# Transformer layer with layer-normalized multi-head attention and gated mixture of experts

A Trainium2 kernel in raw Bass, and a series of changes to it. Each change is traced through the code, then its result is given.

The kernel normalizes 4 batches of 1024 tokens, then runs 32 attention steps, one per batch and head pair, of 16 score units each. A second part runs 8 chunks of 512 tokens through a second normalization, an encoder, a router that keeps the two best of 8 experts, the experts and a decoder. The tensor queue issues matmuls and transposes into PSUM, the scalar queue does exponentials, tanh and copies, the vector queue masks, scales and gates, the pool queue does side arithmetic on SBUF, and the sync queue moves data. Many buffers are views of tensors that an earlier phase has finished with. Explicit semaphores with cumulative counts order every hand-over between queues, and the first chunk's work is interleaved with the tail of the last attention step.

## The inputs

The reference program's inputs, by name, type and shape:

~~~text
L0_attn_resid_stream: float32 [4, 1024, 128]
L0_attn_attn_mask: int32 [2, 256]
L0_attn_W_q: float32 [16, 128, 64]
L0_attn_W_k: float32 [16, 128, 64]
L0_attn_W_v: float32 [16, 128, 64]
L0_attn_W_o: float32 [16, 64, 128]
L0_attn_b_q: float32 [16, 64]
L0_attn_b_k: float32 [16, 64]
L0_attn_b_v: float32 [16, 64]
L0_attn_b_o: float32 [128]
L0_attn_ln_w: float32 [128]
L0_attn_ln_b: float32 [128]
L0_ffn_enc_W: float32 [128, 256]
L0_ffn_enc_b: float32 [256]
L0_ffn_s2c_W: float32 [256, 64]
L0_ffn_s2c_b: float32 [64]
L0_ffn_rW1: float32 [64, 64]
L0_ffn_rb1: float32 [64]
L0_ffn_rW2: float32 [64, 8]
L0_ffn_rb2: float32 [8]
L0_ffn_We1: float32 [8, 64, 128]
L0_ffn_be1: float32 [8, 128]
L0_ffn_We2: float32 [8, 128, 64]
L0_ffn_be2: float32 [8, 64]
L0_ffn_c2s_W: float32 [64, 256]
L0_ffn_c2s_b: float32 [256]
L0_ffn_dec_W: float32 [256, 128]
L0_ffn_dec_b: float32 [128]
L0_ffn_ln_g: float32 [128]
L0_ffn_ln_b: float32 [128]
~~~

## The kernel

This version passes the check below. Parts that the changes do not touch are left out, as marked.

~~~python
from contextlib import ExitStack
import numpy as np
import concourse.bass as bass
from concourse import mybir
F32 = mybir.dt.float32
F32R = mybir.dt.float32r
ACT = mybir.ActivationFunctionType
ALU = mybir.AluOpType
AXIS_X = mybir.AxisListType.X
P = 128
B, S, D = 4, 1024, 128
NH, DH = 16, 64
HP = NH // 2
STEPS = B * HP
QT = S // P
UNITS = 2 * QT
NT = B * S // P
CH = 512
NC = B * S // CH
TC = CH // P
HID, M, E, EH = 256, 64, 8, 128
HB = HID // P
LOW = 32
EPS = 1e-5
GSTEPS = 14
BIG = 3.0e38
TURNS = 8 + 16
HALF_TURNS = TURNS // 2
def build_program(nc, a, out):
    with ExitStack() as ctx:
        def sb(name, shape, dt=F32):
            return ctx.enter_context(nc.sbuf_tensor(name, shape, dt))
        def sem(name):
            return ctx.enter_context(nc.semaphore(name))
        X = sb("X", [P, NT, D])
        xt_dram = nc.dram_tensor("xt_scratch", (P, B * S), F32, kind="Internal").ap()
        IDENT = sb("IDENT", [P, P])
        MASK = sb("MASK", [P, S])
        WO = sb("WO", [P, HP, D])
        WV = sb("WV", [P, NH, DH])
        BV = sb("BV", [P, NH * DH])
        BO = sb("BO", [P, D])
        BQK = sb("BQK", [P, NH])
        BQKS = [sb(f"BQKS{i}", [P, 2]) for i in range(2)]
        QKSCALE = sb("QKSCALE", [P, 1])
        LNW = sb("LNW", [P, 1])
        LNB = sb("LNB", [P, 1])
        EPST = sb("EPST", [P, 1])
        EPS4 = sb("EPS4", [P, 1])
        WQK = [sb(f"WQK{i}", [P, 2, P]) for i in range(2)]
        XTB = [sb(f"XTB{i}", [P, S]) for i in range(2)]
        RAW = sb("RAW", [P, 2, CH])
        RH = sb("RH", [P, 2, S], F32R)
        RL = sb("RL", [P, 2, S], F32R)
        QS = [sb(f"QS{i}", [P, 2, S], F32R) for i in range(2)]
        KH = [sb(f"KH{i}", [P, 2, S], F32R) for i in range(2)]
        KL = [sb(f"KL{i}", [P, 2, S], F32R) for i in range(2)]
        V = [sb(f"V{i}", [P, QT, P]) for i in range(2)]
        SSB = [sb(f"SSB{i}", [P, S]) for i in range(2)]
        PR = [sb(f"PR{i}", [P, S]) for i in range(4)]
        NM = sb("NM", [P, 2 * UNITS])
        L = sb("L", [P, 2 * UNITS])
        RCP = sb("RCP", [P, 2, 8])
        RX = [sb(f"RX{i}", [P, TC, 2, DH]) for i in range(2)]
        RSB = [sb(f"RSB{i}", [P, CH]) for i in range(2)]
        ZN = [sb(f"ZN{i}", [P, CH]) for i in range(2)]
        PT = [sb("PT0", [P, 2, 4, CH]), sb("PT1", [P, 2, 8, CH])]
        NST = PR[3][:, 0:6 * NT].rearrange("p (t c) -> p t c", c=6)
        NMV = PR[3][:, 6 * NT:8 * NT].rearrange("p (t c) -> p t c", c=2)
        NSD, NRS, NVAR, NSD2, NRS2, NSCALE = (PR[3][:, (8 + i) * NT:(9 + i) * NT] for i in range(6))
        NY = [SSB[b % 2][:, :].rearrange("p (t d) -> p t d", d=D) for b in range(B)]
        XST = [XTB[0][:, :], PR[0][:, :], PR[1][:, :], V[1][:, :, :].rearrange("p t d -> p (t d)")]
        LOWER = sb("LOWER", [P, E, E])
        WE1_RAW = XTB[0][:, :].rearrange("p (e h) -> p e h", e=E)
        W2 = XTB[1][:, 0:E * M].rearrange("p (e m) -> p e m", e=E)
        DECW = XTB[1][:, 512:768].rearrange("p (m d) -> p m d", m=HB)
        C2SW = XTB[1][:, 768:1024]
        wv = WV[:, :, :].rearrange("p h e -> p (h e)")
        ENCW = wv[:, 0:256]
        S2CW = wv[:, 256:512].rearrange("p (m c) -> p m c", m=HB)
        DECB = wv[:, 512:640]
        LNG = wv[:, 640:768]
        LNBB = wv[:, 768:896]
        RW1_RAW = wv[:, 896:1024]
        ENCB, S2CB, RB1 = BV[:, 0:2], BV[:, 2:3], BV[:, 3:4]
        RW2, RB2, BE1 = BV[:, 8:16], BV[:, 16:24], BV[:, 24:32]
# ... lines 87 to 90 left out
        SPREAD = KL[0][:, 0, :].rearrange("p (e m) -> p e m", e=E)
        GSTACK = KL[0][:, 1, P:P + CH]
        HIGH = KL[0][:, 0, :]
        HIGH1 = KL[0][:, 1, 0:P]
        ONES = BV[:, 128:256]
        FST = BV[:, 256:256 + 6 * NT].rearrange("p (t c) -> p t c", c=6)
        FMV = BV[:, 448:448 + 2 * NT].rearrange("p (t c) -> p t c", c=2)
        FSD, FRS = BV[:, 512:512 + NT], BV[:, 544:544 + NT]
        CH_ = [KH[0][:, i, 0:CH] for i in range(2)]
        CL_ = [KH[0][:, i, CH:S] for i in range(2)]
        tiled = lambda f: f.rearrange("p (t d) -> p t d", d=P)
        YF, YT = tiled(RAW[:, 0, :]), RAW[:, 1, :]
        ET = [RH[:, 0, i * CH:(i + 1) * CH].bitcast(F32) for i in range(2)]
        C32, T1 = (RH[:, 1, i * CH:(i + 1) * CH].bitcast(F32) for i in range(2))
        GP = tiled(RL[:, 0, 0:CH].bitcast(F32))
        small = lambda i, n=TC * E: RL[:, 0, CH + i:CH + i + n].bitcast(F32)
        twice = lambda x: x[:, :, 0:2 * LOW].rearrange("p t (r e) -> p t r e", r=2)[:, :, :, 0:E]
        per = lambda x: x.rearrange("p (t e) -> p t e", e=E)
        LG, LM, EX, PB, RK, G1 = (per(small(32 * i)) for i in range(6))
        MX, SUM, RSUM, GS, RG = (small(192 + 4 * i, TC) for i in range(5))
        GR, EQ = (RL[:, 1, 256 * i:256 * i + TC * E * E].bitcast(F32).rearrange("p (t e f) -> p t e f", e=E, f=E) for i in range(2))
        F = [PT[1][:, i // 8, i % 8, :] for i in range(11)]
        H, GH, O, SMT = F[0:2], F[2:6], F[6], F[7:9]
        DT, DD = tiled(F[10]), tiled(PT[0][:, 0, 0, :])
        NRM, PRO, OUT = tiled(SSB[0][:, 0:CH]), tiled(SSB[0][:, CH:S]), tiled(SSB[1][:, 0:CH])
        ST2, MV2, SD2, RS2 = (sb("ST2", [P, TC, 6]), sb("MV2", [P, TC, 2]), sb("SD2", [P, TC]), sb("RS2", [P, TC]))
        SP_ = [ctx.enter_context(nc.psum_tensor(f"SPS{i}", [P, S], F32)) for i in range(2)]
        TB = [ctx.enter_context(nc.psum_tensor(f"TB{i}", [P, CH], F32)) for i in range(2)]
        Z = ctx.enter_context(nc.psum_tensor("Z", [P, CH], F32))
        MB = ctx.enter_context(nc.psum_tensor("MB", [P, CH], F32))
        GB = [SP_[0][:, 0:CH], SP_[0][:, CH:S]]
        A0, A1 = SP_[1][:, 0:CH], SP_[1][:, CH:S]
        const_loaded = sem("const_loaded"); bqk_loaded = sem("bqk_loaded")
        x_loaded = [sem(f"x_loaded{b}") for b in range(B)]
        scale_set = sem("scale_set")
        mask_step = sem("mask_step")
        pool_const = sem("pool_const")
        ln_loaded = sem("ln_loaded")
        ln_stats = sem("ln_stats"); ln_aggr = sem("ln_aggr"); ln_sd = sem("ln_sd"); ln_step = sem("ln_step")
        ln_y = sem("ln_y")
        xt_turned = sem("xt_turned"); xt_ready = sem("xt_ready"); bo_added = sem("bo_added")
        xt_stored = [sem(f"xt_stored{b}") for b in range(B)]
        staged = [sem(f"staged{i}") for i in range(2)]
        qks_ready = [sem(f"qks_ready{i}") for i in range(2)]
        qks_first = [sem(f"qks_first{c}") for c in range(2)]
        qk_filled = sem("qk_filled"); qk_evac = sem("qk_evac")
# ... lines 137 to 142 left out
        r_filled = sem("r_filled"); r_evac = sem("r_evac")
        out_filled = sem("out_filled"); out_evac = sem("out_evac")
        f_loaded = sem("f_loaded"); f_high = sem("f_high"); f_weights = sem("f_weights"); zeroed = sem("zeroed")
        f_sums = sem("f_sums"); f_biases = sem("f_biases")
# ... lines 147 to 150 left out
        f_r1 = sem("f_r1"); f_t1 = sem("f_t1"); f_lg = sem("f_lg"); gate_step = sem("gate_step"); f_ex = sem("f_ex")
        f_gates = sem("f_gates"); f_gt = sem("f_gt"); f_ghigh = sem("f_ghigh"); f_glow = sem("f_glow"); f_spread = sem("f_spread")
        f_h = sem("f_h"); f_g = sem("f_g"); f_relu = sem("f_relu"); f_gh = sem("f_gh"); f_w2 = sem("f_w2"); f_o = sem("f_o")
        f_c2s = sem("f_c2s"); f_smt = sem("f_smt"); f_dec = sem("f_dec")
        f_d = sem("f_d"); f_dt = sem("f_dt")
        g_stats = sem("g_stats"); g_aggr = sem("g_aggr"); g_sd = sem("g_sd"); g_rs = sem("g_rs"); g_y = sem("g_y")
        nrm_free = sem("nrm_free"); f_shifted = sem("f_shifted"); f_out = sem("f_out"); stored = sem("stored")
        lower_set = sem("lower_set")
        def wait(eng, s, value):
            if not isinstance(value, int) or value > 0:
                eng.wait_ge(s, value)
        block = ctx.enter_context(nc.Block())
        def each_step(eng, body):
            body(0, 0, 0, True, False)
            with eng.Fori(0, STEPS // 2 - 1) as j:
                body(j * 2 + 1, j, 1, False, False)
                body(j * 2 + 2, j + 1, 0, False, False)
            body(STEPS - 1, STEPS // 2 - 1, 1, False, True)
        FNORM = (slice(0, NT - QT), slice(NT - QT, NT))
        NORM_TILES = (slice(0, QT), slice(QT, NT))
        ZN0 = 1
        ZA, ZB = 4, 9
        VALUES_0 = {15: (0, 1)}
        PREV_VALUES = {0: [(0, (2, 3))], 4: [(1, (0, 1, 2))], 7: [(1, (3, 4, 5))], 10: [(1, (6, 7))]}
        def turns_of(n):
            t = n // 2
            if n < 8:
                return [(n, 0, t + 1)]
            return [(8 + 2 * (n - 8), 0, 4), (9 + 2 * (n - 8), 4, t - 3)]
        def each_chunk(eng, body):
            body(0, 0, True, False)
            with eng.Fori(0, NC // 2 - 1) as j:
                body(j * 2 + 1, 1, False, False)
                body(j * 2 + 2, 0, False, False)
            body(NC - 1, 1, False, True)
        def spread_count(par, half):
            return (half + (1 if par else 0)) * 96
        def staged_count(par, half):
            return (half + 1) * 64 - (32 if par == 0 else 0)
        FFN_LOADS = 27
        def stage(sp, it, par):
# ... lines 192 to 204 left out
        def spread_pairs(par):
            lo, hi = slice(0, DH), slice(DH, P)
            return ((QS[par][lo], RH[lo]), (QS[par][hi], RL[lo]),
                    (KH[par][lo], RH[hi]), (KH[par][hi], RH[hi]),
                    (KL[par][lo], RL[hi]), (KL[par][hi], RL[hi]))
        @block.sync
        def _(sp):
            x_tiles = a["x"].rearrange("b (t p) d -> p (b t) d", p=P)
            def load_x(b):
                sp.dma_start(X[:, b * QT:(b + 1) * QT, :], x_tiles[:, b * QT:(b + 1) * QT, :]).then_inc(x_loaded[b], 16)
            load_x(0)
            sp.dma_start(LNW[:, :], a["ln_w"].rearrange("(d o) -> d o", o=1)).then_inc(ln_loaded, 16)
# ... lines 217 to 227 left out
            def store_xt(b):
                sp.wait_ge(xt_ready, 2 * b + 2)
                sp.dma_start(xt_dram[:, b * S:(b + 1) * S], XST[b]).then_inc(xt_stored[b], 16)
# ... lines 231 to 248 left out
            each_step(sp, body)
            sp.wait_ge(v_filled, STEPS * 2)
            sp.wait_ge(v_evac, STEPS * 2)
            sp.wait_ge(staged[0], staged_count(0, STEPS // 2))
            sp.wait_ge(zeroed, 1)
            col = lambda x: x.rearrange("(o p) -> p o", o=1)
# ... lines 255 to 274 left out
            def store(c):
                sp.wait_ge(f_out, c + 1)
                sp.dma_start(out_tiles[:, bass.ds(c * TC, TC), :], OUT).then_inc(stored, 16)
# ... lines 278 to 280 left out
        def expand(gp, it, g):
            gp.wait_ge(rcp_done, it * 2 + g + 1)
            wait(gp, r_filled, it * 2 + (1 if g else -1))
            gp.nop(nofuse=True)
            gp.tensor_copy(RX[g][:, :, :, :], RCP[:, g, :].rearrange("p (t h) -> p t h", h=2).unsqueeze(3).broadcast_to([P, TC, 2, DH])).then_inc(rx_ready, 1)
# ... lines 286 to 301 left out
        def _(gp):
# ... lines 303 to 318 left out
            for b in range(B):
                gp.wait_ge(ln_y, 2 * b + 2)
                gp.tensor_tensor(X[:, b * QT:(b + 1) * QT, :], X[:, b * QT:(b + 1) * QT, :],
                                 BO[:, :].unsqueeze(1).broadcast_to([P, QT, D]), ALU.add).then_inc(bo_added, 1)
            def body(it, half, par, first, last):
                if not last:
# ... lines 325 to 346 left out
            gp.tensor_tensor(SPREAD[0:2 * LOW], IDENT[0:2 * LOW, 0:E].unsqueeze(2).broadcast_to([2 * LOW, E, P]),
                             IDENT[0:2 * LOW, LOW:LOW + E].unsqueeze(2).broadcast_to([2 * LOW, E, P]), ALU.add).then_inc(f_spread, 1)
            gp.wait_ge(f_rs, 1)
            norm_in(0, 0)
            expand(gp, STEPS - 1, 1)
            norm_in(1, 1)
            gp.wait_ge(exp_done, STEPS * UNITS)
            gp.memset(PRO[:, 0, 0:1], 0.0).then_inc(nrm_free, 1)
            def chunk(c, par, first, last):
                if not last:
                    norm_in((c + 2) % NC, c + 2)
                if first:
                    gp.wait_ge(f_rs, 2)
                else:
                    finish(c - 1)
            each_chunk(gp, chunk)
            finish(NC - 1)
        def pe_qk(pe, par, s, bank=MB):
            h, c = s % 2, s // 2
            pe.matmul(bank[:, :], WQK[par][:, h, :], XTB[par][:, c * CH:(c + 1) * CH], start=True, stop=True).then_inc(qk_filled, 1)
        def pe_v(pe, it, par, s, bank=MB):
            for k in range(TC):
# ... lines 369 to 380 left out
        def pe_turn(pe, it, n):
            pe.wait_ge(exp_done, it * UNITS + n + 1)
            for idx, j0, nb in turns_of(n):
                wait(pe, t_copied_act if idx % 2 == 0 else t_copied_dve, it * HALF_TURNS + idx // 2)
                for k in range(nb):
                    last = pe.transpose(TB[idx % 2][:, k * P:(k + 1) * P], PR[n % 4][:, (j0 + k) * P:(j0 + k + 1) * P], IDENT[:, :])
                last.then_inc(t_filled, 1)
        def pe_values(pe, it, par, g, j):
            if j == 0:
                done = it * HALF_TURNS + (4 if g == 0 else HALF_TURNS)
                pe.wait_ge(t_copied_act, done)
                pe.wait_ge(t_copied_dve, done)
                pe.wait_ge(v_evac, (it + 1) * 2)
                wait(pe, zn_done, it * 2 + g)
            off = (j - g * TC) * P if j >= g * TC else 0
            nj = (g + 1) * TC
            for h in range(2):
                last = pe.matmul(Z[h * DH:(h + 1) * DH, off:CH], V[par][:, j, h * DH:(h + 1) * DH], PT[g][:, h, j, off:CH],
                                 start=(j == 0), stop=(j == nj - 1))
            if j == nj - 1:
                last.then_inc(pv_done, 1)
        def pe_spread_sums(pe, it, g):
            pe.wait_ge(rx_ready, it * 2 + g + 1)
            for i in range(TC):
                last = pe.transpose(MB[:, i * P:(i + 1) * P], RX[g][:, i, :, :].rearrange("p h e -> p (h e)"), IDENT[:, :])
            last.then_inc(r_filled, 1)
        def pe_out(pe, it, g):
            pe.wait_ge(zn_done, it * 2 + g + 1)
            for i in range(TC):
                last = pe.matmul(MB[:, i * P:(i + 1) * P], ZN[g][:, i * P:(i + 1) * P],
                                 WO[:, bass.ds(it % HP, 1), :].rearrange("p o d -> p (o d)"), start=True, stop=True)
            last.then_inc(out_filled, 1)
        def pe_slot(pe, it, half, par, first, last, n):
            if n == 0:
                pe.wait_ge(qks_first[0], 96) if first else pe.wait_ge(qks_ready[par], spread_count(par, half))
            if n == 8 and first:
                pe.wait_ge(qks_first[1], 96)
# ... lines 418 to 433 left out
            if n == 7 and not first:
                pe.wait_ge(out_evac, it * 2 - 1)
                pe_spread_sums(pe, it - 1, 1)
            if n == 12:
# ... lines 438 to 445 left out
            if n in (14, 15) and not last:
                if n == 14 and first:
                    pe.wait_ge(r_evac, 1)
                elif n == 14:
                    pe.wait_ge(out_evac, it * 2)
                else:
                    pe.wait_ge(v_evac, it * 2 + 3)
# ... lines 453 to 461 left out
            for j in VALUES_0.get(n, ()):
                pe_values(pe, it, par, 0, j)
        def pe_norm_turn(pe, k):
            pe.wait_ge(f_y, k + 1)
            wait(pe, f_t1, k)
            for i in range(TC):
                last = pe.transpose(A0[:, i * P:(i + 1) * P], YF[:, i, :], IDENT[:, :])
            last.then_inc(f_turned, 1)
        def pe_encode(pe, c):
            pe.wait_ge(f_yt, c + 1)
            wait(pe, gate_step, c * GSTEPS - GSTEPS + 1)
            for m, bank in ((0, A1), (1, A0)):
                pe.matmul(bank, ENCW[:, m * P:(m + 1) * P], YT, start=True, stop=True).then_inc(f_enc, 1)
        def pe_cont(pe, c):
            pe.wait_ge(f_et, c * 2 + 2)
            for m in range(HB):
                last = pe.matmul(A1, S2CW[:, m, :], ET[m], start=(m == 0), stop=(m == HB - 1))
            last.then_inc(f_s2c, 1)
        def pe_router(pe, c, par):
            pe.wait_ge(f_cl, c + 1)
            pe.matmul(A0, RW1, CH_[par], start=True, stop=False)
            pe.matmul(A0, RW1, CL_[par], start=False, stop=True).then_inc(f_r1, 1)
        def pe_logits(pe, c):
            pe.wait_ge(f_t1, c + 1)
            for k in range(TC):
                last = pe.matmul(A1[:, k * E:(k + 1) * E], T1[:, k * P:(k + 1) * P], RW2, start=True, stop=True)
            last.then_inc(f_lg, 1)
        def pe_gate_turn(pe, c):
            pe.wait_ge(f_gates, c + 1)
            wait(pe, f_gh, c * E - 1)
            for k in range(TC):
                last = pe.transpose(GB[0][:, k * P:(k + 1) * P], GP[:, k, :], IDENT[:, :])
            last.then_inc(f_gt, 1)
        def pe_hidden(pe, c, par, e):
            wait(pe, f_relu, c * E + e - 1)
            pe.matmul(TB[e % 2][:, :], WE1[:, e, :], CH_[par], start=True, stop=False)
            pe.matmul(TB[e % 2][:, :], WE1[:, e, :], CL_[par], start=False, stop=True).then_inc(f_h, 1)
        def pe_gates(pe, c, e):
            if e == 0:
                pe.wait_ge(f_glow, c + 1)
            wait(pe, f_gh, c * E + e - 1)
            pe.matmul(GB[e % 2], SPREAD[0:2 * LOW, e, :], GSTACK[0:2 * LOW], start=True, stop=True).then_inc(f_g, 1)
        def pe_experts(pe, c, p):
            pe.wait_ge(f_gh, c * E + 2 * p + 2)
            if p == 0:
                wait(pe, f_o, c)
            for e in (2 * p, 2 * p + 1):
                last = pe.matmul(Z[(e % 2) * M:(e % 2 + 1) * M, :], W2[:, e, :], GH[e % 4], start=(p == 0), stop=(e == E - 1))
            if p == E // 2 - 1:
                for be2 in (BE2H, BE2L):
                    last = pe.matmul(Z[0:M, :], be2[0:2 * LOW], GSTACK[0:2 * LOW], start=False, stop=be2 is BE2L)
            last.then_inc(f_w2, 1)
        def pe_c2s(pe, c, m, bank=MB):
            if m == 0:
                pe.wait_ge(f_o, c + 1)
            elif bank is MB:
                pe.wait_ge(f_smt, c * 2 + 1)
            pe.matmul(bank[:, :], C2SW[:, m * P:(m + 1) * P], O, start=True, stop=True).then_inc(f_c2s, 1)
        def pe_decode(pe, c):
            pe.wait_ge(f_smt, c * 2 + 2)
            for k in range(TC):
                for m in range(HB):
                    last = pe.matmul(MB[:, k * P:(k + 1) * P], SMT[m][:, k * P:(k + 1) * P], DECW[:, m, :], start=(m == 0), stop=(m == HB - 1))
            last.then_inc(f_dec, 1)
        @block.tensor
        def _(pe):
            pe.wait_ge(pool_const, 1)
            def turn_norm(b):
                for r in range(2):
# ... lines 531 to 533 left out
                    for k in range(r * TC, (r + 1) * TC):
                        last = pe.transpose(SP_[b % 2][:, k * P:(k + 1) * P], NY[b][:, k, :], IDENT[:, :])
                    last.then_inc(xt_turned, 1)
            turn_norm(0)
# ... lines 538 to 551 left out
            def body(it, half, par, first, last):
                for n in range(UNITS):
                    pe_slot(pe, it, half, par, first, last, n)
            each_step(pe, body)
            it, par = STEPS - 1, 1
            pe_turn(pe, it, UNITS - 3)
            pe_values(pe, it, par, 0, 2)
            pe_values(pe, it, par, 0, 3)
            pe.wait_ge(s_masked, STEPS * UNITS)
            pe.wait_ge(f_weights, 7)
            pe.matmul(GB[0][:, 0:D], ONES, DECW[:, 0, :], start=True, stop=False)
            pe.matmul(GB[0][:, 0:D], ONES, DECW[:, 1, :], start=False, stop=True)
            pe.matmul(GB[0][:, D:D + 8], S2CW[:, 0, :], ONES[:, 0:8], start=True, stop=False)
            pe.matmul(GB[0][:, D:D + 8], S2CW[:, 1, :], ONES[:, 0:8], start=False, stop=True).then_inc(f_sums, 1)
            pe_norm_turn(pe, 0)
            pe_turn(pe, it, UNITS - 2)
            pe_encode(pe, 0)
            pe_turn(pe, it, UNITS - 1)
            pe.wait_ge(r_evac, STEPS * 2 - 1)
            pe_out(pe, it, 0)
            for j in (0, 1):
                pe_values(pe, it, par, 1, j)
            pe_cont(pe, 0)
            for j in (2, 3, 4):
                pe_values(pe, it, par, 1, j)
            pe_router(pe, 0, 0)
            for j in (5, 6, 7):
                pe_values(pe, it, par, 1, j)
            pe_logits(pe, 0)
            pe.wait_ge(out_evac, STEPS * 2 - 1)
            pe_spread_sums(pe, STEPS - 1, 1)
            pe_norm_turn(pe, 1)
            pe.wait_ge(r_evac, STEPS * 2)
            pe_out(pe, it, 1)
            pe.wait_ge(t_copied_act, STEPS * HALF_TURNS)
            pe.wait_ge(t_copied_dve, STEPS * HALF_TURNS)
            pe.wait_ge(out_evac, STEPS * 2)
            pe.wait_ge(f_biases, 2)
            pe.wait_ge(f_spread, 1)
            def chunk(c, par, first, last):
                for e in (0, 1):
                    pe_hidden(pe, c, par, e)
                if not first:
                    pe_c2s(pe, c - 1, 0)
                pe_gate_turn(pe, c)
                if not last:
                    pe_encode(pe, c + 1)
                if not first:
                    pe_c2s(pe, c - 1, 1)
                for e in (0, 1):
                    pe_gates(pe, c, e)
                for e in (2, 3):
                    pe_hidden(pe, c, par, e)
                if not last:
                    pe_cont(pe, c + 1)
                for e in (2, 3):
                    pe_gates(pe, c, e)
                pe_experts(pe, c, 0)
                if not first:
                    pe_decode(pe, c - 1)
                for e in (4, 5):
                    pe_hidden(pe, c, par, e)
                if not last:
                    pe_router(pe, c + 1, 1 - par)
                for e in (4, 5):
                    pe_gates(pe, c, e)
                pe_experts(pe, c, 1)
                if not last:
                    pe_logits(pe, c + 1)
                for e in (6, 7):
                    pe_hidden(pe, c, par, e)
                for e in (6, 7):
                    pe_gates(pe, c, e)
                pe_experts(pe, c, 2)
                if not last:
                    pe_norm_turn(pe, c + 2)
                pe_experts(pe, c, 3)
            each_chunk(pe, chunk)
# ... lines 630 to 632 left out
        def copy_turn(eng, which, it, n):
            t, h = n // 2, n % 2
            g, tq = t // TC, t % TC
            for idx, j0, nb in turns_of(n):
                if idx % 2 == which:
                    eng.wait_ge(t_filled, it * TURNS + idx + 1)
                    dst = PT[g][:, h, j0:j0 + nb, tq * P:(tq + 1) * P]
                    src = TB[idx % 2][:, 0:nb * P].rearrange("p (j q) -> p j q", q=P)
                    if which == 0:
                        eng.activation(dst, src, ACT.Copy).then_inc(t_copied_act, 1)
                    else:
                        eng.tensor_copy(dst, src).then_inc(t_copied_dve, 1)
        def dve_reciprocal(v, it, g, par):
            v.wait_ge(exp_done, it * UNITS + 8 * g + 8)
            wait(v, rx_ready, it * 2 + (1 if g else -1))
            c0 = par * UNITS + g * 8
            v.reciprocal(RCP[:, g, :], L[:, c0:c0 + 8]).then_inc(rcp_done, 1)
        def dve_zn(v, it, g):
            v.wait_ge(pv_done, it * 2 + g + 1)
            v.wait_ge(r_evac, it * 2 + g + 1)
            v.tensor_tensor(ZN[g][:, :], Z[:, :], RSB[g][:, :], ALU.mult).then_inc(zn_done, 1)
        def dve_out(v, it, g):
            v.wait_ge(out_filled, it * 2 + g + 1)
            xs = X[:, bass.ds((it // HP) * QT + g * TC, TC), :]
            v.tensor_tensor(xs, xs, MB[:, :].rearrange("p (t d) -> p t d", d=D), ALU.add).then_inc(out_evac, 1)
        def dve_v(v, it, par, s, bank=MB):
            v.wait_ge(v_filled, it * 2 + s + 1)
# ... lines 660 to 674 left out
        def dve_biases(v):
            v.wait_ge(f_sums, 1)
            v.tensor_tensor(DECB, DECB, GB[0][:, 0:D], ALU.add).then_inc(f_biases, 1)
            v.tensor_tensor(S2CB, S2CB, GB[0][:, D:D + 1], ALU.add).then_inc(f_biases, 1)
        def f_norm_stats(v, tiles):
            for t in tiles:
                v.bn_stats(FST[:, t, :], X[:, t, :]).then_inc(f_stats, 1)
            for t in tiles:
                v.wait_ge(f_stats, t + 1)
                v.bn_aggr(FMV[:, t, :], FST[:, t, :]).then_inc(f_aggr, 1)
        def f_norm_scale(v, i):
            v.wait_ge(f_sd, i + 1)
            v.reciprocal(FRS[:, FNORM[i]], FSD[:, FNORM[i]]).then_inc(f_rs, 1)
        def dve_slot(v, it, half, par, first, last, n):
# ... lines 689 to 691 left out
            v.nop(nofuse=True)
            v.tensor_tensor_reduce(out=SSB[n % 2][:, 0:w], in0=SP_[n % 2][:, 0:w], in1=MASK[:, S - w:S], scale=1.0, scalar=BIG,
                                   op0=ALU.add, op1=ALU.min, accum_out=NM[:, par * UNITS + n:par * UNITS + n + 1]).then_inc(s_masked, 1)
            if not first:
                if n == ZN0:
                    dve_zn(v, it - 1, 0)
                if n == 1:
                    dve_reciprocal(v, it - 1, 1, 1 - par)
                if n == 5:
                    v.wait_ge(bo_added, B)
                    dve_out(v, it - 1, 0)
                if n == 11:
                    dve_zn(v, it - 1, 1)
                if n == 13:
                    dve_out(v, it - 1, 1)
            if n == 9:
                dve_reciprocal(v, it, 0, par)
# ... lines 709 to 712 left out
            if last and n == 0:
                v.wait_ge(v_evac, STEPS * 2)
                v.memset(BV[:, 0:P], 0.0).then_inc(zeroed, 1)
                v.memset(ONES, 1.0).then_inc(zeroed, 1)
# ... lines 717 to 723 left out
                copy_turn(v, 1, it, n - 3)
            elif not first:
                copy_turn(v, 1, it - 1, UNITS + n - 3)
            if last and 1 <= n <= 8:
                if n == 1:
                    v.wait_ge(out_evac, (STEPS - QT) * 2)
                f_norm_stats(v, range(3 * n - 3, 3 * n))
        def gates_1(v, c):
            v.wait_ge(f_lg, c + 1)
            s = c * GSTEPS
            v.tensor_tensor(LG, per(A1[:, 0:TC * E]), RB2.unsqueeze(1).broadcast_to([P, TC, E]), ALU.add).then_inc(gate_step, 1)
            v.wait_ge(gate_step, s + 1)
            v.tensor_reduce(MX, LG, AXIS_X, ALU.max).then_inc(gate_step, 1)
            v.wait_ge(gate_step, s + 2)
            v.tensor_tensor(LM, LG, MX.unsqueeze(2).broadcast_to([P, TC, E]), ALU.subtract).then_inc(gate_step, 1)
        def gates_2(v, c, beside):
            s = c * GSTEPS + 3
            over = lambda x: x.unsqueeze(2).broadcast_to([P, TC, E])
            first = PB.unsqueeze(3).broadcast_to([P, TC, E, E])
            other = PB.unsqueeze(2).broadcast_to([P, TC, E, E])
            def step(op, n):
                op.then_inc(gate_step, 1)
                if n in beside:
                    beside[n]()
                v.wait_ge(gate_step, s + n)
            v.wait_ge(f_ex, c + 1)
            step(v.tensor_reduce(SUM, EX, AXIS_X, ALU.add), 1)
            step(v.reciprocal(RSUM, SUM), 2)
            step(v.tensor_tensor(PB, EX, over(RSUM), ALU.mult), 3)
            step(v.tensor_tensor(EQ, other, first, ALU.is_equal), 4)
            step(v.tensor_tensor(EQ, EQ, LOWER[:, :, :].unsqueeze(1).broadcast_to([P, TC, E, E]), ALU.mult), 5)
            step(v.tensor_tensor(GR, other, first, ALU.is_gt), 6)
            step(v.tensor_tensor(GR, GR, EQ, ALU.add), 7)
            step(v.tensor_reduce(RK, GR, AXIS_X, ALU.add), 8)
            step(v.scalar_tensor_tensor(G1, RK, 1.5, PB, ALU.is_lt, ALU.mult), 9)
            step(v.tensor_reduce(GS, G1, AXIS_X, ALU.add), 10)
            step(v.reciprocal(RG, GS), 11)
            wait(v, f_gt, c)
            v.tensor_tensor(twice(GP), G1.unsqueeze(2).broadcast_to([P, TC, 2, E]),
                            RG.unsqueeze(2).unsqueeze(3).broadcast_to([P, TC, 2, E]), ALU.mult).then_inc(f_gates, 1)
        def dve_gates_low(v, c):
            low = slice(LOW, 2 * LOW)
            v.wait_ge(f_ghigh, c + 1)
            v.tensor_tensor(GSTACK[low], GB[0][low], GSTACK[low].bitcast(F32), ALU.subtract).then_inc(f_glow, 1)
        def dve_low(v, c, par):
            v.wait_ge(f_c32, c * 2 + 2)
            v.tensor_tensor(CL_[par], C32, CH_[par].bitcast(F32), ALU.subtract).then_inc(f_cl, 1)
        def dve_gate(v, c, e):
            v.wait_ge(f_relu, c * E + e + 1)
            v.wait_ge(f_g, c * E + e + 1)
            wait(v, f_w2, c * 4 + e // 2 - 1)
            v.tensor_tensor(GH[e % 4], H[e % 2], GB[e % 2], ALU.mult).then_inc(f_gh, 1)
        def dve_decoded(v, c):
            v.wait_ge(f_dec, c + 1)
            v.tensor_tensor(DD, tiled(MB[:, :]), DECB.unsqueeze(1).broadcast_to([P, TC, D]), ALU.add).then_inc(f_d, 1)
        def dve_out_stats(v, c):
            v.wait_ge(f_dt, c + 1)
            for k in range(TC):
                v.bn_stats(ST2[:, k, :], DT[:, k, :]).then_inc(g_stats, 1)
            for k in range(TC):
                v.wait_ge(g_stats, c * TC + k + 1)
                v.nop(nofuse=True)
                v.bn_aggr(MV2[:, k, :], ST2[:, k, :]).then_inc(g_aggr, 1)
# ... lines 787 to 795 left out
        def _(v):
# ... lines 797 to 800 left out
            def norm_stats(b):
                v.wait_ge(x_loaded[b], 16)
                for k in range(b * QT, (b + 1) * QT):
                    v.bn_stats(NST[:, k, :], X[:, k, :]).then_inc(ln_stats, 1)
                for k in range(b * QT, (b + 1) * QT):
                    v.wait_ge(ln_stats, k + 1)
                    v.bn_aggr(NMV[:, k, :], NST[:, k, :]).then_inc(ln_aggr, 1)
            def norm_scale(i, t):
                def step(op, n):
                    op.then_inc(ln_step, 1)
                    v.wait_ge(ln_step, i * 5 + n)
# ... lines 812 to 818 left out
            def norm_apply(b):
                if b >= 2:
                    v.wait_ge(xt_turned, 2 * (b - 1))
                for k in range(QT):
                    t = b * QT + k
                    op = v.tensor_scalar(NY[b][:, k, :], X[:, t, :], NMV[:, t, 0:1], NSCALE[:, t:t + 1], ALU.subtract, ALU.mult)
                    if k % TC == TC - 1:
                        op.then_inc(ln_y, 1)
# ... lines 827 to 839 left out
            def body(it, half, par, first, last):
                for n in range(UNITS):
                    dve_slot(v, it, half, par, first, last, n)
            each_step(v, body)
            it = STEPS - 1
            dve_zn(v, it, 0)
            for n in range(3):
                copy_turn(v, 1, it, UNITS + n - 3)
            dve_reciprocal(v, it, 1, 1)
            dve_out(v, it, 0)
            dve_biases(v)
            v.wait_ge(out_evac, STEPS * 2 - 1)
            f_norm_stats(v, range(NT - QT, NT - TC))
            v.wait_ge(zeroed, 3)
            dve_low(v, 0, 0)
            gates_1(v, 0)
            gates_2(v, 0, {ZA: lambda: dve_zn(v, it, 1), ZB: lambda: dve_out(v, it, 1)})
            def chunk(c, par, first, last):
                dve_gates_low(v, c)
                for e in range(4):
                    dve_gate(v, c, e)
                if not last:
                    dve_low(v, c + 1, 1 - par)
                if not first:
                    dve_decoded(v, c - 1)
                dve_gate(v, c, 4)
                dve_gate(v, c, 5)
                if first:
                    v.wait_ge(out_evac, STEPS * 2)
                    f_norm_stats(v, range(NT - TC, NT))
                else:
                    dve_out_stats(v, c - 1)
                if not last:
                    gates_1(v, c + 1)
                    gates_2(v, c + 1, {1: lambda: dve_gate(v, c, 6), 2: lambda: dve_gate(v, c, 7)})
                else:
                    dve_gate(v, c, 6)
                    dve_gate(v, c, 7)
                if first:
                    f_norm_scale(v, 1)
                else:
                    dve_out_norm(v, c - 1)
            each_chunk(v, chunk)
            dve_decoded(v, NC - 1)
            dve_out_stats(v, NC - 1)
            dve_out_norm(v, NC - 1)
        def act_qk(act, it, s, bias, bank=MB):
            h, c = s % 2, s // 2
            act.wait_ge(qk_filled, it * 4 + s + 1)
            wait(act, split_done, it * 4 + s - 1)
            act.activation(RAW[:, s % 2, :], bank[:, :], ACT.Identity, bias=bias[:, h:h + 1], scale=QKSCALE[:, 0:1]).then_inc(qk_evac, 1)
        def act_sums(act, it, g):
            act.wait_ge(r_filled, it * 2 + g + 1)
            wait(act, zn_done, it * 2 + (1 if g else -1))
            act.activation(RSB[g][:, :], MB[:, :], ACT.Copy).then_inc(r_evac, 1)
        def weight_halves(act, r):
            act.wait_ge(f_loaded, FFN_LOADS * 16)
            raw, high, stack = ((XTB[0][:, :], HIGH, QS[0][:, 0, :]), (RW1_RAW, HIGH1, RW1))[r // 2]
            if r % 2 == 0:
                act.activation(high, raw, ACT.Copy).then_inc(f_high, 1)
            else:
                act.activation(stack[0:M], raw[0:M], ACT.Copy).then_inc(f_high, 1)
        def f_deviations(act, i):
            act.wait_ge(f_aggr, FNORM[i].stop)
            act.activation(FSD[:, FNORM[i]], FMV[:, FNORM[i], 1], ACT.Sqrt, bias=EPST[:, 0:1]).then_inc(f_sd, 1)
        def act_slot(act, it, half, par, first, last, n):
            if n < 4 and not last:
                act_qk(act, it + 1, n, BQKS[1 - par])
            if n == 7 and not first:
                act_sums(act, it - 1, 1)
            if n == 12:
                act_sums(act, it, 0)
            if last and 9 <= n <= 11:
                weight_halves(act, n - 9)
# ... lines 914 to 926 left out
            elif not first:
                act.wait_ge(t_filled, (it - 1) * TURNS + turns_of(UNITS + n - 4)[-1][0] + 1)
            act.activation(PR[n % 4][:, 0:w], SSB[n % 2][:, 0:w], ACT.Exp, bias=NM[:, col:col + 1], scale=-1.0,
                           accum_out=L[:, col:col + 1]).then_inc(exp_done, 1)
        @block.scalar
        def _(act):
# ... lines 933 to 957 left out
            def body(it, half, par, first, last):
                for n in range(UNITS):
                    act_slot(act, it, half, par, first, last, n)
            each_step(act, body)
            it = STEPS - 1
            copy_turn(act, 0, it, UNITS - 3)
            def turned(k):
                act.wait_ge(f_turned, k + 1)
                act.activation(YT, A0, ACT.Copy).then_inc(f_yt, 1)
            def encoded(c):
                for m, bank in ((0, A1), (1, A0)):
                    act.wait_ge(f_enc, c * 2 + m + 1)
                    act.activation(ET[m], bank, ACT.Tanh, bias=ENCB[:, m:m + 1], scale=0.5).then_inc(f_et, 1)
            def cont(c, par):
                act.wait_ge(f_s2c, c + 1)
                wait(act, f_cl, c)
                act.activation(C32, A1, ACT.Identity, bias=S2CB).then_inc(f_c32, 1)
                act.activation(CH_[par], A1, ACT.Identity, bias=S2CB).then_inc(f_c32, 1)
            def routed(c):
                act.wait_ge(f_r1, c + 1)
                act.activation(T1, A0, ACT.Tanh, bias=RB1).then_inc(f_t1, 1)
            def exps(c):
                act.wait_ge(gate_step, c * GSTEPS + 3)
                act.activation(EX, LM, ACT.Exp).then_inc(f_ex, 1)
            def gates_high(c):
                act.wait_ge(f_gt, c + 1)
                act.activation(GSTACK[0:2 * LOW], GB[0][0:2 * LOW], ACT.Copy).then_inc(f_ghigh, 1)
            def hidden(c, e):
                act.wait_ge(f_h, c * E + e + 1)
                wait(act, f_gh, c * E + e - 1)
                act.activation(H[e % 2], TB[e % 2][:, :], ACT.Relu, bias=BE1[:, e:e + 1]).then_inc(f_relu, 1)
            def experts(c):
                act.wait_ge(f_w2, c * 4 + 4)
                act.activation(O, Z[:, :], ACT.Copy).then_inc(f_o, 1)
            def out_hidden(c, m, bank=MB):
                act.wait_ge(f_c2s, c * 2 + m + 1)
                act.activation(SMT[m], bank[:, :], ACT.Tanh, bias=C2SB[:, m:m + 1], scale=0.5).then_inc(f_smt, 1)
            def decoded(c):
                act.wait_ge(f_d, c + 1)
                act.activation(DT, DD, ACT.Tanh, scale=0.5).then_inc(f_dt, 1)
            def out_deviation(c):
                act.wait_ge(g_aggr, (c + 1) * TC)
                act.activation(SD2[:, :], MV2[:, :, 1], ACT.Sqrt, bias=EPS4[:, 0:1]).then_inc(g_sd, 1)
            act.wait_ge(f_weights, 7)
            turned(0)
            copy_turn(act, 0, it, UNITS - 2)
            copy_turn(act, 0, it, UNITS - 1)
            encoded(0)
            act.wait_ge(f_biases, 2)
            cont(0, 0)
            routed(0)
            exps(0)
            act_sums(act, it, 1)
            turned(1)
            def chunk(c, par, first, last):
                hidden(c, 0)
                hidden(c, 1)
                if not first:
                    out_hidden(c - 1, 0)
                gates_high(c)
                if not last:
                    encoded(c + 1)
                if not first:
                    out_hidden(c - 1, 1)
                hidden(c, 2)
                hidden(c, 3)
                if not last:
                    cont(c + 1, 1 - par)
                hidden(c, 4)
                hidden(c, 5)
                if not first:
                    decoded(c - 1)
                if not last:
                    routed(c + 1)
                hidden(c, 6)
                if not last:
                    exps(c + 1)
                hidden(c, 7)
                if first:
                    f_deviations(act, 1)
                else:
                    out_deviation(c - 1)
                if not last:
                    turned(c + 2)
                experts(c)
            each_chunk(act, chunk)
# ... lines 1044 to 1047 left out
_NAMES = {
# ... lines 1049 to 1055 left out
def kernel(**inputs):
# ... lines 1057 to 1060 left out
    for short, name in _NAMES.items():
        arr = np.ascontiguousarray(inputs[name])
        arrays[f"in_{short}"] = arr
        args[short] = nc.dram_tensor(f"in_{short}", arr.shape, mybir.dt.from_np(arr.dtype), kind="ExternalInput").ap()
    out = nc.dram_tensor("out_x", (B, S, D), F32, kind="ExternalOutput").ap()
# ... lines 1066 to 1069 left out
~~~

## The check

Each version is built for the chip and then run in the instruction-level simulator with its race detector on. The run must end, and the outputs must be finite and agree with the reference within bounds. A version can fail by a data race (a PSUM bank conflict among them), a semaphore race, a deadlock, NaN or inf, wrong values, a read of memory that it has not written, or a refusal by the build. The simulator fills memory that was never written with NaN and refuses most reads of bytes that still belong to an earlier tile.

## Change 1, to the kernel above

~~~diff
--- before.py
+++ after.py
@@ -169,7 +169,7 @@
         FNORM = (slice(0, NT - QT), slice(NT - QT, NT))
         NORM_TILES = (slice(0, QT), slice(QT, NT))
         ZN0 = 1
-        ZA, ZB = 4, 9
+        G6, G7 = 0, 1
         VALUES_0 = {15: (0, 1)}
         PREV_VALUES = {0: [(0, (2, 3))], 4: [(1, (0, 1, 2))], 7: [(1, (3, 4, 5))], 10: [(1, (6, 7))]}
         def turns_of(n):
@@ -569,20 +569,18 @@
             pe_turn(pe, it, UNITS - 1)
             pe.wait_ge(r_evac, STEPS * 2 - 1)
             pe_out(pe, it, 0)
-            for j in (0, 1):
+            for j in range(QT // 2):
                 pe_values(pe, it, par, 1, j)
             pe_cont(pe, 0)
-            for j in (2, 3, 4):
+            for j in range(QT // 2, QT):
                 pe_values(pe, it, par, 1, j)
-            pe_router(pe, 0, 0)
-            for j in (5, 6, 7):
-                pe_values(pe, it, par, 1, j)
-            pe_logits(pe, 0)
             pe.wait_ge(out_evac, STEPS * 2 - 1)
             pe_spread_sums(pe, STEPS - 1, 1)
-            pe_norm_turn(pe, 1)
+            pe_router(pe, 0, 0)
             pe.wait_ge(r_evac, STEPS * 2)
             pe_out(pe, it, 1)
+            pe_logits(pe, 0)
+            pe_norm_turn(pe, 1)
             pe.wait_ge(t_copied_act, STEPS * HALF_TURNS)
             pe.wait_ge(t_copied_dve, STEPS * HALF_TURNS)
             pe.wait_ge(out_evac, STEPS * 2)
@@ -736,8 +734,9 @@
             v.tensor_reduce(MX, LG, AXIS_X, ALU.max).then_inc(gate_step, 1)
             v.wait_ge(gate_step, s + 2)
             v.tensor_tensor(LM, LG, MX.unsqueeze(2).broadcast_to([P, TC, E]), ALU.subtract).then_inc(gate_step, 1)
-        def gates_2(v, c, beside):
+        def gates_2(v, c, beside=()):
             s = c * GSTEPS + 3
+            beside = dict(beside)
             over = lambda x: x.unsqueeze(2).broadcast_to([P, TC, E])
             first = PB.unsqueeze(3).broadcast_to([P, TC, E, E])
             other = PB.unsqueeze(2).broadcast_to([P, TC, E, E])
@@ -852,8 +851,10 @@
             f_norm_stats(v, range(NT - QT, NT - TC))
             v.wait_ge(zeroed, 3)
             dve_low(v, 0, 0)
+            dve_zn(v, it, 1)
+            dve_out(v, it, 1)
             gates_1(v, 0)
-            gates_2(v, 0, {ZA: lambda: dve_zn(v, it, 1), ZB: lambda: dve_out(v, it, 1)})
+            gates_2(v, 0)
             def chunk(c, par, first, last):
                 dve_gates_low(v, c)
                 for e in range(4):
@@ -871,7 +872,7 @@
                     dve_out_stats(v, c - 1)
                 if not last:
                     gates_1(v, c + 1)
-                    gates_2(v, c + 1, {1: lambda: dve_gate(v, c, 6), 2: lambda: dve_gate(v, c, 7)})
+                    gates_2(v, c + 1, [(G6, lambda: dve_gate(v, c, 6)), (G7, lambda: dve_gate(v, c, 7))])
                 else:
                     dve_gate(v, c, 6)
                     dve_gate(v, c, 7)
@@ -1005,10 +1006,10 @@
             encoded(0)
             act.wait_ge(f_biases, 2)
             cont(0, 0)
+            act_sums(act, it, 1)
             routed(0)
+            turned(1)
             exps(0)
-            act_sums(act, it, 1)
-            turned(1)
             def chunk(c, par, first, last):
                 hidden(c, 0)
                 hidden(c, 1)
~~~

The change reorders the last attention step's tail against the first router work on three engines, and passes `gates_2` its side work as pairs keyed by `G6, G7 = 0, 1`. Two things are to be checked: whether the new orders of `pe_spread_sums`, `act_sums` and `dve_zn` leave no cycle of waits, and whether each key equals a step `n`, so that both `dve_gate` calls are issued.

`pe_spread_sums(pe, STEPS - 1, 1)` now precedes `pe_router(pe, 0, 0)`, `act_sums(act, it, 1)` precedes `routed(0)`, and `dve_low(v, 0, 0)` precedes `dve_zn(v, it, 1)`. `r_filled` 64 lets `act_sums` raise `r_evac` to 64; `f_cl` 1 releases the router; `zn_done` 64 releases `pe_out`. Then `routed(0)`, `pe_logits`, `pe_norm_turn(pe, 1)` and `gates_1(v, 0)` follow, so the tail closes no circle.

`gates_2` calls `step` with `n` from 1 to 11. Key 1 issues `dve_gate(v, c, 7)`, but key 0 equals no step, so `dve_gate(v, c, 6)` is not issued. Chunk 0 adds 7 to `f_gh`. `pe_experts(pe, c, 2)` needs 6 and brings `f_w2` to 3; `pe_experts(pe, c, 3)` needs 8 and holds the tensor queue.

On the scalar queue `experts(0)` waits for `f_w2` 4, ahead of `gates_high(1)`. On the vector queue `dve_gates_low(v, 1)` waits for `f_ghigh` 2, ahead of chunk 1's first `dve_gate`, the next to add to `f_gh`. Tensor waits for vector, vector for scalar, scalar for tensor.

Verdict: it deadlocks.

Result: the version deadlocked.

~~~text
DeadlockException: Deadlock detected!
simulate(): machine quiescent with 20 timeline(s) still parked — deadlock:
  Core 0: DVE waits for ACT, ACT waits for PE, PE waits for DVE.
  The program has branches, so an instruction said to be still to come may never run.
  Core 0: DVE is stuck at I-3402 (TensorTensor, kernel.py:766): f_ghigh (Sem174) is 1 and must be >= 2. ACT I-4521 (Activation, kernel.py:985) would add 1, but comes 13 instructions after I-4488, where ACT is stuck; 2 more instructions would add to it.
  Core 0: ACT is stuck at I-4488 (Activation, kernel.py:992): f_w2 (Sem181) is 3 and must be >= 4. PE I-1989 (Matmult, kernel.py:512) would add 1, but comes 3 instructions after I-1986, where PE is stuck;
~~~

## Change 2, to the kernel above

~~~diff
--- before.py
+++ after.py
@@ -169,7 +169,7 @@
         FNORM = (slice(0, NT - QT), slice(NT - QT, NT))
         NORM_TILES = (slice(0, QT), slice(QT, NT))
         ZN0 = 1
-        ZA, ZB = 4, 9
+        G6, G7 = 0, 1
         VALUES_0 = {15: (0, 1)}
         PREV_VALUES = {0: [(0, (2, 3))], 4: [(1, (0, 1, 2))], 7: [(1, (3, 4, 5))], 10: [(1, (6, 7))]}
         def turns_of(n):
@@ -736,8 +736,9 @@
             v.tensor_reduce(MX, LG, AXIS_X, ALU.max).then_inc(gate_step, 1)
             v.wait_ge(gate_step, s + 2)
             v.tensor_tensor(LM, LG, MX.unsqueeze(2).broadcast_to([P, TC, E]), ALU.subtract).then_inc(gate_step, 1)
-        def gates_2(v, c, beside):
+        def gates_2(v, c, beside=()):
             s = c * GSTEPS + 3
+            beside = dict(beside)
             over = lambda x: x.unsqueeze(2).broadcast_to([P, TC, E])
             first = PB.unsqueeze(3).broadcast_to([P, TC, E, E])
             other = PB.unsqueeze(2).broadcast_to([P, TC, E, E])
@@ -852,8 +853,10 @@
             f_norm_stats(v, range(NT - QT, NT - TC))
             v.wait_ge(zeroed, 3)
             dve_low(v, 0, 0)
+            dve_zn(v, it, 1)
+            dve_out(v, it, 1)
             gates_1(v, 0)
-            gates_2(v, 0, {ZA: lambda: dve_zn(v, it, 1), ZB: lambda: dve_out(v, it, 1)})
+            gates_2(v, 0)
             def chunk(c, par, first, last):
                 dve_gates_low(v, c)
                 for e in range(4):
~~~

The change issues the last `dve_zn` and `dve_out` before `gates_1(v, 0)` instead of inside `gates_2`, whose `beside` becomes optional, and replaces `ZA, ZB` with `G6, G7`. Two things are to be checked: whether `dve_zn`'s wait on `r_evac` can be met given where `act_sums` and `exps(0)` stand on the scalar queue, and whether nothing still reads `ZA` or `ZB`.

`act_sums` runs at slot 12 of all 32 steps and at slot 7 of 31 of them, so `r_evac` stands at 63 when the steps end. The 64th increment is `act_sums(act, it, 1)`, which stands on the scalar queue behind `exps(0)`. `exps(0)` waits for `gate_step` 3, and those three increments come from `gates_1(v, 0)`. The diff puts `dve_zn(v, it, 1)` ahead of `gates_1(v, 0)`, and it waits for `r_evac` at `it * 2 + g + 1` = 64.

The circle is closed. The vector queue holds at `r_evac` 63 of 64 with `gate_step` still 0; the scalar queue holds in `exps(0)` at 0 of 3, with the missing `act_sums` behind it. The tensor queue joins them at `pe.wait_ge(r_evac, STEPS * 2)`, ahead of `pe_out(pe, it, 1)`.

`ZA` and `ZB` stood in the dictionary of the `gates_2(v, 0, ...)` call that the diff replaces. That call now passes nothing, and `dict(())` is empty; the chunk's call has literal keys 1 and 2. The names do no harm, and the run stops in the tail.

Verdict: it deadlocks.

Result: the version deadlocked.

~~~text
DeadlockException: Deadlock detected!
simulate(): machine quiescent with 18 timeline(s) still parked — deadlock:
  core 0 I-1903: parked on SemWait { wait: SyncWait { sync_type: semaphore, id: 145, ant_name: Some("r_evac"), wait_mode: sem_ge_imm, wait_value: Some(64), wait_reg: None }, receive_overhead_ns: 12 }
  core 0 I-3285: parked on SemWait { wait: SyncWait { sync_type: semaphore, id: 145, ant_name: Some("r_evac"), wait_mode: sem_ge_imm, wait_value: Some(64), wait_reg: None }, receive_overhead_ns: 7 }
  core 0 I-3287: parked on DeviceAcquire { device: Engine { engine: DVE, component: WAIT_STAGE }, role: OTHER, parts: DeviceParts { mask: 65535, mode: 0 } }
  core 0 I-3289: parked on DeviceAcquire { device: Engine { engine: DVE, component: WAIT_STAGE }, role: OTHER, parts: DeviceParts { mask: 65535, mode: 0 } }
[cut]
~~~

## Change 3, to the kernel above

~~~diff
--- before.py
+++ after.py
@@ -169,7 +169,7 @@
         FNORM = (slice(0, NT - QT), slice(NT - QT, NT))
         NORM_TILES = (slice(0, QT), slice(QT, NT))
         ZN0 = 1
-        ZA, ZB = 4, 9
+        G6, G7 = 3, 4
         VALUES_0 = {15: (0, 1)}
         PREV_VALUES = {0: [(0, (2, 3))], 4: [(1, (0, 1, 2))], 7: [(1, (3, 4, 5))], 10: [(1, (6, 7))]}
         def turns_of(n):
@@ -569,20 +569,18 @@
             pe_turn(pe, it, UNITS - 1)
             pe.wait_ge(r_evac, STEPS * 2 - 1)
             pe_out(pe, it, 0)
-            for j in (0, 1):
+            for j in range(QT // 2):
                 pe_values(pe, it, par, 1, j)
             pe_cont(pe, 0)
-            for j in (2, 3, 4):
+            for j in range(QT // 2, QT):
                 pe_values(pe, it, par, 1, j)
-            pe_router(pe, 0, 0)
-            for j in (5, 6, 7):
-                pe_values(pe, it, par, 1, j)
-            pe_logits(pe, 0)
             pe.wait_ge(out_evac, STEPS * 2 - 1)
             pe_spread_sums(pe, STEPS - 1, 1)
-            pe_norm_turn(pe, 1)
+            pe_router(pe, 0, 0)
             pe.wait_ge(r_evac, STEPS * 2)
             pe_out(pe, it, 1)
+            pe_logits(pe, 0)
+            pe_norm_turn(pe, 1)
             pe.wait_ge(t_copied_act, STEPS * HALF_TURNS)
             pe.wait_ge(t_copied_dve, STEPS * HALF_TURNS)
             pe.wait_ge(out_evac, STEPS * 2)
@@ -736,8 +734,9 @@
             v.tensor_reduce(MX, LG, AXIS_X, ALU.max).then_inc(gate_step, 1)
             v.wait_ge(gate_step, s + 2)
             v.tensor_tensor(LM, LG, MX.unsqueeze(2).broadcast_to([P, TC, E]), ALU.subtract).then_inc(gate_step, 1)
-        def gates_2(v, c, beside):
+        def gates_2(v, c, beside=()):
             s = c * GSTEPS + 3
+            beside = dict(beside)
             over = lambda x: x.unsqueeze(2).broadcast_to([P, TC, E])
             first = PB.unsqueeze(3).broadcast_to([P, TC, E, E])
             other = PB.unsqueeze(2).broadcast_to([P, TC, E, E])
@@ -852,8 +851,10 @@
             f_norm_stats(v, range(NT - QT, NT - TC))
             v.wait_ge(zeroed, 3)
             dve_low(v, 0, 0)
+            dve_zn(v, it, 1)
+            dve_out(v, it, 1)
             gates_1(v, 0)
-            gates_2(v, 0, {ZA: lambda: dve_zn(v, it, 1), ZB: lambda: dve_out(v, it, 1)})
+            gates_2(v, 0)
             def chunk(c, par, first, last):
                 dve_gates_low(v, c)
                 for e in range(4):
@@ -871,7 +872,7 @@
                     dve_out_stats(v, c - 1)
                 if not last:
                     gates_1(v, c + 1)
-                    gates_2(v, c + 1, {1: lambda: dve_gate(v, c, 6), 2: lambda: dve_gate(v, c, 7)})
+                    gates_2(v, c + 1, [(G6, lambda: dve_gate(v, c, 6)), (G7, lambda: dve_gate(v, c, 7))])
                 else:
                     dve_gate(v, c, 6)
                     dve_gate(v, c, 7)
@@ -1005,10 +1006,10 @@
             encoded(0)
             act.wait_ge(f_biases, 2)
             cont(0, 0)
+            act_sums(act, it, 1)
             routed(0)
+            turned(1)
             exps(0)
-            act_sums(act, it, 1)
-            turned(1)
             def chunk(c, par, first, last):
                 hidden(c, 0)
                 hidden(c, 1)
~~~

The change reorders the last attention step's tail against the first router work on three engines, and keys the chunk's side work in `gates_2` by `G6, G7 = 3, 4`. Two things are to be checked: whether the moved `act_sums`, `dve_zn`, `pe_router` and `pe_logits` leave no cycle of waits, and whether `dve_gate` 6 and 7 at steps 3 and 4 still supply every `f_gh` wait.

`act_sums(act, it, 1)` waits for `r_filled` 64 from `pe_spread_sums(pe, STEPS - 1, 1)`, which stands before `pe_router`, and for `zn_done` 63. It raises `r_evac` to 64. `dve_low(v, 0, 0)` gives `f_cl` 1 to the router before `dve_zn(v, it, 1)` waits for `r_evac` and raises `zn_done` to 64 for `pe_out(pe, it, 1)`, and `dve_out` follows. `routed(0)` takes `f_r1` from the router and frees `pe_logits` through `f_t1`; `pe_norm_turn(pe, 1)` then feeds `turned(1)`. `gates_1(v, 0)` takes `f_lg` and supplies `gate_step` 3 to `exps(0)`. Each wait is met by earlier work.

Steps run from 1 to 11, so keys 3 and 4 issue both gates, and chunk `c` adds 8 to `f_gh`. Gates 4 and 5 come before `gates_2` and give `c * E + 6`, enough for `hidden(c, 7)`, `pe_gates(pe, c, 7)` and `pe_experts(pe, c, 2)`. Gates 6 and 7 then find `f_relu`, `f_g` and `f_w2` supplied and bring `f_gh` to `c * E + 8` for `pe_experts(pe, c, 3)`. Apart from these two gates, steps 1 to 4 wait only on the vector queue's own `gate_step`.

Verdict: it passes the check.

Result: the version passed the check.

## Change 4, on top of change 3

~~~diff
--- before.py
+++ after.py
@@ -169,7 +169,7 @@
         FNORM = (slice(0, NT - QT), slice(NT - QT, NT))
         NORM_TILES = (slice(0, QT), slice(QT, NT))
         ZN0 = 1
-        G6, G7 = 3, 4
+        G6, G7 = 0, 1
         VALUES_0 = {15: (0, 1)}
         PREV_VALUES = {0: [(0, (2, 3))], 4: [(1, (0, 1, 2))], 7: [(1, (3, 4, 5))], 10: [(1, (6, 7))]}
         def turns_of(n):
@@ -872,7 +872,7 @@
                     dve_out_stats(v, c - 1)
                 if not last:
                     gates_1(v, c + 1)
-                    gates_2(v, c + 1, [(G6, lambda: dve_gate(v, c, 6)), (G7, lambda: dve_gate(v, c, 7))])
+                    gates_2(v, c + 1, {1: lambda: dve_gate(v, c, 6), 2: lambda: dve_gate(v, c, 7)})
                 else:
                     dve_gate(v, c, 6)
                     dve_gate(v, c, 7)
~~~

The change sets `G6, G7` to 0 and 1 and gives the chunk's `gates_2` call a literal dictionary with keys 1 and 2. Two things are to be checked: whether `dve_gate` 6 and 7 are each issued once per chunk, at steps whose waits on `f_relu` and `f_g` can be met, and whether no instruction's place still depends on `G6` or `G7`.

`step` runs with `n` from 1 to 11, so keys 1 and 2 each match once: `dve_gate(v, c, 6)` follows the sum and `dve_gate(v, c, 7)` the reciprocal. The last chunk issues both on its `else` arm. Gate 6 needs `f_relu` at `c * E + 7`; `hidden(c, 6)` supplies it and stands before `exps(c + 1)`, whose `f_ex` lets `gates_2` begin. Gate 7 needs `c * E + 8` from `hidden(c, 7)`, which waits for `f_gh` at `c * E + 6`. `pe_gates(pe, c, 6)` and `pe_gates(pe, c, 7)` wait for `f_gh` at `c * E + 5` and `c * E + 6`. Gates 4 and 5 stand earlier on the vector queue and supply all three. `f_w2` at `c * 4 + 2` comes from `pe_experts(pe, c, 1)`, which waits for `f_gh` at `c * E + 4`. Then `f_gh` reaches `c * E + 8` and `pe_experts(pe, c, 3)` proceeds.

`G6` and `G7` were the keys of the list that the diff removes in the version it starts from. The new keys are literals, so the values 0 and 1 place no instruction, and key 0 is never looked up.

Verdict: it passes the check.

Result: the version passed the check.
